# A change to a kernel

A Trainium2 kernel in raw Bass. Each change is traced through the code before it is run; then its result is given, and at the end why.

## The inputs

From the reference program:

~~~python
kernel_name = 'mk_dlrm_tower_d1_rec_r8_f0e18f'
~~~

The reference program's inputs, by name, type and shape:

~~~text
dense_ctx: float32 [512, 16]
ids: int32 [512, 50]
tbl_0: float32 [1250, 16]
tbl_1: float32 [125000, 16]
tbl_2: float32 [125000, 16]
tbl_3: float32 [125000, 16]
tbl_4: float32 [12500, 16]
tbl_5: float32 [125000, 16]
tbl_6: float32 [1000, 16]
tbl_7: float32 [1250, 16]
tbl_8: float32 [125000, 16]
tbl_9: float32 [1000, 16]
tbl_10: float32 [1000, 16]
tbl_11: float32 [125000, 16]
tbl_12: float32 [1250, 16]
tbl_13: float32 [1250, 16]
tbl_14: float32 [1250, 16]
tbl_15: float32 [125000, 16]
tbl_16: float32 [1000, 16]
tbl_17: float32 [1000, 16]
tbl_18: float32 [12500, 16]
tbl_19: float32 [125000, 16]
tbl_20: float32 [125000, 16]
tbl_21: float32 [1250, 16]
tbl_22: float32 [1250, 16]
tbl_23: float32 [12500, 16]
tbl_24: float32 [1250, 16]
tbl_25: float32 [12500, 16]
tbl_26: float32 [1000, 16]
tbl_27: float32 [1000, 16]
tbl_28: float32 [1000, 16]
tbl_29: float32 [1250, 16]
tbl_30: float32 [1250, 16]
tbl_31: float32 [125000, 16]
tbl_32: float32 [1250, 16]
tbl_33: float32 [1250, 16]
tbl_34: float32 [12500, 16]
tbl_35: float32 [12500, 16]
tbl_36: float32 [125000, 16]
tbl_37: float32 [125000, 16]
tbl_38: float32 [1250, 16]
tbl_39: float32 [1000, 16]
tbl_40: float32 [125000, 16]
tbl_41: float32 [12500, 16]
tbl_42: float32 [1000, 16]
tbl_43: float32 [12500, 16]
tbl_44: float32 [1000, 16]
tbl_45: float32 [125000, 16]
tbl_46: float32 [12500, 16]
tbl_47: float32 [1250, 16]
tbl_48: float32 [1250, 16]
tbl_49: float32 [12500, 16]
W_top1: float32 [1241, 512]
b_top1: float32 [512]
W_top2: float32 [512, 256]
b_top2: float32 [256]
W_top3: float32 [256, 1]
~~~

## The kernel

This version passes the check below.

~~~python
import itertools
from contextlib import ExitStack
import numpy as np
import concourse.bass as bass
from concourse import mybir
P = 128
B = 512
TILES = B // P
F = 50
D = 16
W = 2 * D
ROWS = [1250, 125000, 125000, 125000, 12500, 125000, 1000, 1250, 125000, 1000, 1000, 125000, 1250,
        1250, 1250, 125000, 1000, 1000, 12500, 125000, 125000, 1250, 1250, 12500, 1250, 12500, 1000,
        1000, 1000, 1250, 1250, 125000, 1250, 1250, 12500, 12500, 125000, 125000, 1250, 1000, 125000,
        12500, 1000, 12500, 1000, 125000, 12500, 1250, 1250, 12500]
R = 10
SMALL = [f for f in range(F) if ROWS[f] <= R * P]
LARGE = [f for f in range(F) if ROWS[f] > R * P]
SLOTS = SMALL + LARGE
NS = len(SMALL)
NL = len(LARGE)
H1 = 512
H2 = 256
Q = 4
QP = P // Q
SIDE = 64
HJ = QP // 2
J = HJ // 2
CH = 12
GC = CH + 1
XS = 1
YS = XS + CH
MS = YS + CH
HALF = NL // 2
UPPER = NS - 1
MID = UPPER + NS
LATE = MID + CH
COLS = LATE + CH - 1
WIDE = SIDE - 1
XB = COLS - WIDE
TAIL = 4
CUT = YS - TAIL
BC = 4
SC = 3
WC = 3 * SC
NBC = -(-NS // BC)
NWC = -(-NS // WC)
NSC = -(-NS // SC)
ROUND = 1.5 * 2 ** 23
TABLE_PARTS = [(0, SC), (SC, 3 * SC), (3 * SC, 6 * SC), (6 * SC, NS)]
def field_groups(size):
    return [(a, min(a + size, NS)) for a in range(0, NS, size)]
def build_tower(nc, quotients, ids, ids_t, extra, small, w1, w2, b2, w3, ident_in, iota_in, out, *tables):
    f32 = mybir.dt.float32
    bf16 = mybir.dt.bfloat16
    i32 = mybir.dt.int32
    ALU = mybir.AluOpType
    ACT = mybir.ActivationFunctionType
    AX = mybir.AxisListType
    ctx = ExitStack()
    with ctx:
        def sb(name, shape, dt=f32):
            return ctx.enter_context(nc.sbuf_tensor(name, shape, dt))
        def ps(name, shape):
            return ctx.enter_context(nc.psum_tensor(name, shape, f32))
        def sem(name):
            return ctx.enter_context(nc.semaphore(name))
        ids_sb = sb("ids_sb", [P, TILES, F], i32)
        ids_t_sb = sb("ids_t_sb", [NS, B], i32)
        ident = sb("ident", [P, P])
        iota = sb("iota", [P, 3 + R])
        table = sb("table", [P, NS, R * D])
        w1_sb = sb("w1_sb", [P, CH, H1])
        w2_sb = sb("w2_sb", [P, H1 // P, H2])
        b2_sb = sb("b2_sb", [1, H2])
        w3_sb = sb("w3_sb", [P, H2])
        ident_bf = sb("ident_bf", [P, P], bf16)
        quot_f = sb("quot_f", [NS, B])
        quot_t = sb("quot_t", [P, B], bf16)
        wide = sb("wide", [P, 2, NS * P], bf16)
        quot = sb("quot", [P, TILES, NS])
        rem = sb("rem", [P, TILES, NS])
        mask = sb("mask", [P, TILES, NS, R])
        onehot = sb("onehot", [P, 2, NS, P])
        square = sb("square", [P, BC * P])
        picked = sb("picked", [P, 3, SC, D, R])
        fixed = sb("fixed", [P, 2, 2 * NS - 1, W])
        moving = sb("moving", [P, TILES, MS, W])
        scols = sb("scols", [P, 2, QP, COLS])
        mcols = sb("mcols", [P, 2, QP, MS])
        blocks = sb("blocks", [P, 2, QP, MS, Q])
        z = sb("z", [P, TILES, CH, P])
        ones = sb("ones", [1, P])
        h1t = sb("h1t", [P, H1 // P, P])
        h2w = sb("h2w", [P, H2])
        y = sb("y", [P, TILES])
        gram = ps("gram", [P, Q, 512])
        p1 = ps("p1", [P, H1])
        pt = ps("pt", [P, BC * P])
        psm = ps("psm", [P, 2, 512])
        ids_loaded = sem("ids_loaded")
        ids_t_loaded = sem("ids_t_loaded")
        consts_loaded = sem("consts_loaded")
        tables_loaded = [sem(f"tables_loaded{n}") for n in range(len(TABLE_PARTS))]
        w1_loaded = sem("w1_loaded")
        w2_loaded = sem("w2_loaded")
        extra_loaded = sem("extra_loaded")
        cleared = sem("cleared")
        tail_gathered = sem("tail_gathered")
        mid_gathered = [sem(f"mid_gathered{t}") for t in range(TILES)]
        late_gathered = [sem(f"late_gathered{t}") for t in range(TILES)]
        quot_stored = sem("quot_stored")
        wide_loaded = [sem(f"wide_loaded{t}") for t in range(TILES)]
        selector_ready = sem("selector_ready")
        quot_ready = sem("quot_ready")
        ones_ready = sem("ones_ready")
        bcast_made = sem("bcast_made")
        bcast_used = sem("bcast_used")
        onehot_ready = sem("onehot_ready")
        squared = sem("squared")
        rows_made = sem("rows_made")
        rows_used = sem("rows_used")
        folded = sem("folded")
        padded = sem("padded")
        smalls_placed = sem("smalls_placed")
        small_cols = sem("small_cols")
        mid_cols = sem("mid_cols")
        late_cols = sem("late_cols")
        mid_upper = sem("mid_upper")
        late_upper = sem("late_upper")
        zeroed = [sem(f"zeroed{n}") for n in range(2)]
        cleaned = sem("cleaned")
        mid_blocks = [sem(f"mid_blocks{n}") for n in range(2)]
        late_blocks = [sem(f"late_blocks{n}") for n in range(2)]
        y_made = sem("y_made")
        x_made = sem("x_made")
        y_copied = [sem(f"y_copied{n}") for n in range(2)]
        x_copied = [sem(f"x_copied{n}") for n in range(2)]
        pair_copied = [sem(f"pair_copied{n}") for n in range(2)]
        sums_made = sem("sums_made")
        h1t_ready = sem("h1t_ready")
        tail_sums = [sem(f"tail_sums{k}") for k in range(H1 // P)]
        tail_ready = [sem(f"tail_ready{k}") for k in range(H1 // P)]
        p2_made = sem("p2_made")
        y_ready = sem("y_ready")
        stored = sem("stored")
        dve_step = sem("dve_step")
        block = ctx.enter_context(nc.Block())
        top_mask = iota[:, 2 + R:3 + R]
        def gram_out(bank, cols, j, a, b):
            g = gram[SIDE * (j // HJ):SIDE * (j // HJ) + cols, bank + j % HJ // J, 0:QP * GC]
            return g.rearrange("p (c q j) -> p c q j", c=GC, q=Q)[:, a:b, :, j % J]
        def diagonal(copy, t, q, a, b):
            return copy(blocks[QP * q:QP * (q + 1), t % 2, :, a:b, q], mcols[QP * q:QP * (q + 1), t % 2, :, a:b])
        def unload(copy, t, half, h, bank, a, b, chunk):
            g = gram[SIDE * half:SIDE * half + WIDE, bank:bank + 2, 0:QP * GC].rearrange("p n (c j) -> p c n j", c=GC)
            to = z[SIDE * h:SIDE * h + WIDE, t, chunk:chunk + (b - a) // 2, SIDE * half:SIDE * (half + 1)]
            return copy(to.rearrange("p k (n j) -> p k n j", n=2),
                        g[:, 1 + a:1 + b].rearrange("p (k h) n j -> p k h n j", h=2)[:, :, h])
        def unload_pair(copy, t, half):
            return copy(z[SIDE:SIDE + 1, t, 0, SIDE * half:SIDE * (half + 1)].rearrange("p (n j) -> p n j", n=2),
                        gram[SIDE * half:SIDE * half + 1, 0:2, 0:QP])
        def hidden_sums(t, k):
            if t < TILES - 1:
                return p1[:, P * k:P * (k + 1)]
            return (psm[:, 0, 0:P], psm[:, 1, 0:P], p1[:, 0:P], gram[:, 2, 0:P])[k]
        @block.sync
        def _(sp):
            sp.dma_start(ids_sb[:], ids).then_inc(ids_loaded, 16)
            sp.dma_start(ids_t_sb[:], ids_t).then_inc(ids_t_loaded, 16)
            sp.dma_start(iota[:], iota_in).then_inc(consts_loaded, 16)
            sp.dma_start(ident[:], ident_in).then_inc(consts_loaded, 16)
            for n, (a, b) in enumerate(TABLE_PARTS):
                sp.dma_start(table[:, a:b, :], small.rearrange("p (s c) -> p s c", s=NS)[:, a:b, :]
                             ).then_inc(tables_loaded[n], 16)
            sp.wait_ge(quot_ready, 1)
            sp.dma_start(quotients.rearrange("t (s b) -> s t b", s=NS),
                         quot_t[0:NS, :].rearrange("s (t b) -> s t b", t=TILES)).then_inc(quot_stored, 16)
            sp.wait_ge(quot_stored, 16)
            for t in range(1, 3):
                sp.dma_start(wide[:, t % 2, :], quotients[t:t + 1].to_broadcast([P, NS * P])
                             ).then_inc(wide_loaded[t], 16)
            sp.dma_start(w1_sb[:], w1.rearrange("p (c n) -> p c n", c=CH)).then_inc(w1_loaded, 16)
            for side in range(2):
                sp.dma_start(z[SIDE * side + WIDE:SIDE * (side + 1)], extra[side:side + 1]).then_inc(extra_loaded, 16)
            sp.dma_start(w2_sb[:], w2.rearrange("(k p) n -> p k n", p=P)).then_inc(w2_loaded, 16)
            sp.dma_start(b2_sb[:], b2).then_inc(w2_loaded, 16)
            sp.dma_start(w3_sb[:], w3.to_broadcast([P, H2])).then_inc(w2_loaded, 16)
            sp.wait_ge(onehot_ready, NBC + NWC)
            sp.dma_start(wide[:, 1, :], quotients[3:4].to_broadcast([P, NS * P])).then_inc(wide_loaded[3], 16)
            sp.wait_ge(y_ready, TILES)
            sp.dma_start(out.rearrange("(p t) o -> p (t o)", t=TILES), y[:]).then_inc(stored, 16)
            sp.wait_ge(stored, 16)
        @block.gpsimd
        def _(pool):
            pool.wait_ge(ids_loaded, 16)
            for t in range(TILES):
                for n in range(HALF):
                    nc.gpsimd.indirect_dma_start(
                        moving[:, t, YS + n, 0:D], None, tables[n],
                        bass.IndirectOffsetOnAxis(ap=ids_sb[:, t, NS + n:NS + n + 1], axis=0),
                    ).then_inc(mid_gathered[t], 16)
                for n in range(HALF):
                    nc.gpsimd.indirect_dma_start(
                        moving[:, t, XS + n, 0:D], None, tables[HALF + n],
                        bass.IndirectOffsetOnAxis(ap=ids_sb[:, t, NS + HALF + n:NS + HALF + n + 1], axis=0),
                    ).then_inc(tail_gathered if t == TILES - 1 and XS + n >= CUT else late_gathered[t], 16)
        @block.scalar
        def _(act):
            def zeros(shape):
                n, m = shape
                return moving[:, 0, 0, 0:D].unsqueeze(1).unsqueeze(1).to_broadcast([P, n, m, D])
            act.wait_ge(padded, 1)
            nc.scalar.copy(fixed[:, :, UPPER:, D:], zeros((2, NS))).then_inc(cleaned, 1)
            nc.scalar.copy(fixed[:, :, 0:UPPER, 0:D], zeros((2, UPPER))).then_inc(cleaned, 1)
            act.wait_ge(consts_loaded, 32)
            nc.scalar.copy(ident_bf[:], ident[:]).then_inc(selector_ready, 1)
            def onehots_first():
                for u, (a, b) in enumerate(field_groups(BC)):
                    act.wait_ge(bcast_made, u + 1)
                    if u >= 1:
                        act.wait_ge(onehot_ready, u)
                    nc.scalar.activation(square[:, 0:(b - a) * P], pt[:, 0:(b - a) * P], ACT.Square,
                                         bias=iota[:, 1 + R:2 + R]).then_inc(bcast_used, 1)
                    act.wait_ge(bcast_used, u + 1)
                    nc.scalar.activation(onehot[:, 0, a:b, :],
                                         square[:, 0:(b - a) * P].rearrange("p (f b) -> p f b", b=P),
                                         ACT.Relu, bias=1.0, scale=-1.0).then_inc(onehot_ready, 1)
            def onehots(t, u):
                a, b = field_groups(WC)[u]
                n = NWC * (t - 1) + u
                if u == 0:
                    act.wait_ge(wide_loaded[t], 16)
                    if t >= 2:
                        act.wait_ge(rows_made, NSC * (t - 1))
                nc.scalar.activation(onehot[:, t % 2, a:b, :],
                                     wide[:, t % 2, P * a:P * b].rearrange("p (f b) -> p f b", b=P), ACT.Square,
                                     bias=iota[:, 1 + R:2 + R]).then_inc(squared, 1)
                act.wait_ge(squared, n + 1)
                nc.scalar.activation(onehot[:, t % 2, a:b, :], onehot[:, t % 2, a:b, :],
                                     ACT.Relu, bias=1.0, scale=-1.0).then_inc(onehot_ready, 1)
            def place_smalls(t):
                act.wait_ge(folded, NSC * (t + 1))
                act.wait_ge(padded, 1)
                act.wait_ge(cleaned, 2)
                nc.scalar.copy(moving[:, t, YS:, D:], fixed[:, t % 2, UPPER:UPPER + CH, 0:D]).then_inc(smalls_placed, 1)
                nc.scalar.copy(moving[:, t, 0:YS, D:], fixed[:, t % 2, UPPER + CH + 1:, 0:D]).then_inc(smalls_placed, 1)
                if t >= 2:
                    act.wait_ge(small_cols, t - 1)
                nc.scalar.copy(fixed[:, t % 2, 0:UPPER, D:], fixed[:, t % 2, UPPER + 1:, 0:D]).then_inc(smalls_placed, 1)
            def raise_mid(t):
                act.wait_ge(mid_cols, t + 1)
                if t >= 2:
                    act.wait_ge(y_made, 2 * (t - 1))
                    act.wait_ge(x_made, 2 * (t - 1))
                act.wait_ge(zeroed[t % 2], 1)
                for q in range(2):
                    diagonal(nc.scalar.copy, t, q, YS, MS).then_inc(mid_blocks[0], 1)
                nc.scalar.activation(scols[:, t % 2, :, MID:LATE], mcols[:, t % 2, :, YS:], ACT.Copy,
                                     scale=top_mask).then_inc(mid_upper, 1)
            def raise_late(t, a, b):
                n = t + (2 if a else 1)
                act.wait_ge(late_cols, n)
                for q in range(2):
                    diagonal(nc.scalar.copy, t, q, a, b).then_inc(late_blocks[0], 1)
                first, last = max(a, XS), min(b, YS - 1)
                if a:
                    act.wait_ge(x_made, 2 * n - 2)
                nc.scalar.activation(scols[:, t % 2, :, LATE + first - XS:LATE + last - XS],
                                     mcols[:, t % 2, :, first:last], ACT.Copy, scale=top_mask).then_inc(late_upper, 1)
            def unload_y(t):
                act.wait_ge(y_made, 2 * (t + 1))
                for h in range(2):
                    unload(nc.scalar.copy, t, 0, h, 2, 0, CH, 0).then_inc(y_copied[0], 1)
            def unload_x(t, a, b):
                act.wait_ge(x_made, 2 * (t + (2 if a else 1)))
                for h in range(2):
                    unload(nc.scalar.copy, t, 0, h, 0, a, b, (CH + a) // 2).then_inc(x_copied[0], 1)
                if not a:
                    act.wait_ge(y_copied[0], 2 * (t + 1))
                    unload_pair(nc.scalar.copy, t, 0).then_inc(pair_copied[0], 1)
            def hidden(t):
                act.wait_ge(sums_made, t + 1)
                if t >= 1:
                    act.wait_ge(p2_made, t)
                nc.scalar.activation(h1t[:], p1[:].rearrange("p (k b) -> p k b", b=P), ACT.Relu).then_inc(h1t_ready, 1)
            def hidden_part(k):
                act.wait_ge(tail_sums[k], 1)
                if k == 0:
                    act.wait_ge(p2_made, TILES - 1)
                nc.scalar.activation(h1t[:, k, :], hidden_sums(TILES - 1, k), ACT.Relu).then_inc(tail_ready[k], 1)
            onehots_first()
            for u in range(NWC):
                onehots(1, u)
            place_smalls(0)
            raise_mid(0)
            unload_y(0)
            onehots(2, 0)
            raise_late(0, 0, YS)
            place_smalls(1)
            unload_x(0, 0, CH)
            onehots(2, 1)
            onehots(2, 2)
            nc.scalar.copy(blocks[:, 1].rearrange("p j s q -> p (j s q)").rearrange("p (n m d) -> p n m d", m=2, d=D),
                           zeros((QP * MS * Q // (2 * D), 2))).then_inc(zeroed[1], 1)
            raise_mid(1)
            unload_y(1)
            hidden(0)
            onehots(3, 0)
            place_smalls(2)
            raise_late(1, 0, YS)
            onehots(3, 1)
            unload_x(1, 0, CH)
            onehots(3, 2)
            raise_mid(2)
            hidden(1)
            unload_y(2)
            place_smalls(3)
            raise_late(2, 0, YS)
            unload_x(2, 0, CH)
            hidden(2)
            raise_mid(3)
            unload_y(3)
            raise_late(3, 0, CUT)
            unload_x(3, 0, CH - TAIL)
            raise_late(3, CUT, YS)
            unload_x(3, CH - TAIL, CH)
            hidden_part(0)
            hidden_part(2)
        @block.vector
        def _(dve):
            steps = [0]
            def step(ins):
                steps[0] += 1
                ins.then_inc(dve_step, 1)
                dve.wait_ge(dve_step, steps[0])
            nc.vector.memset(moving[:, :, 0, 0:D], 0.0).then_inc(padded, 1)
            nc.vector.memset(ones[:], 1.0).then_inc(ones_ready, 1)
            step(nc.vector.memset(quot_t[:], 0.0))
            nc.vector.memset(blocks[:, 0], 0.0).then_inc(zeroed[0], 1)
            dve.wait_ge(ids_t_loaded, 16)
            step(nc.vector.tensor_scalar(quot_f[:], ids_t_sb[:], -(R - 1) / 2, 1.0 / R, ALU.add, ALU.mult))
            nc.vector.tensor_scalar(quot_t[0:NS, :], quot_f[:], ROUND, -ROUND, ALU.add, ALU.add).then_inc(quot_ready, 1)
            dve.wait_ge(ids_loaded, 16)
            step(nc.vector.tensor_scalar(quot[:], ids_sb[:, :, 0:NS], -(R - 1) / 2, 1.0 / R, ALU.add, ALU.mult))
            step(nc.vector.tensor_scalar(quot[:], quot[:], ROUND, -ROUND, ALU.add, ALU.add))
            step(nc.vector.scalar_tensor_tensor(rem[:], quot[:], -float(R), ids_sb[:, :, 0:NS],
                                                ALU.mult, ALU.add))
            for r in range(R):
                ins = nc.vector.tensor_scalar(mask[:, :, :, r], rem[:], float(r), None, ALU.is_equal)
            step(ins)
            def fold(t, u):
                m = NSC * t + u
                a, b = field_groups(SC)[u]
                dve.wait_ge(rows_used, m + 1)
                if t >= 2 and u == 0:
                    dve.wait_ge(smalls_placed, 3 * (t - 1))
                nc.vector.tensor_reduce(fixed[:, t % 2, UPPER + a:UPPER + b, 0:D], picked[:, m % 3, 0:b - a], AX.X,
                                        ALU.add).then_inc(folded, 1)
            def pick(t, u):
                m = NSC * t + u
                a, b = field_groups(SC)[u]
                k = b - a
                dve.wait_ge(rows_made, m + 1)
                if m >= 3:
                    dve.wait_ge(folded, m - 2)
                nc.vector.tensor_tensor(picked[:, m % 3, 0:k],
                                        psm[:, m % 2, 0:k * R * D].rearrange("p (f r d) -> p f d r", r=R, d=D),
                                        mask[:, t, a:b, :].unsqueeze(2).to_broadcast([P, k, D, R]),
                                        ALU.mult).then_inc(rows_used, 1)
            def smalls(t, first, last):
                for u in range(first, last):
                    pick(t, u)
                    fold(t, u)
            def turn_smalls(t):
                dve.wait_ge(cleaned, 2)
                dve.wait_ge(smalls_placed, 3 * (t + 1))
                if t >= 2:
                    dve.wait_ge(y_made, 2 * (t - 1))
                    dve.wait_ge(x_made, 2 * (t - 1))
                nc.vector.transpose(scols[:, t % 2, :, 0:MID].rearrange("p j s -> p s j"),
                                    fixed[:, t % 2]).then_inc(small_cols, 1)
            def turn_mid(t):
                dve.wait_ge(mid_gathered[t], 16 * HALF)
                nc.vector.transpose(mcols[:, t % 2, :, YS:].rearrange("p j s -> p s j"),
                                    moving[:, t, YS:]).then_inc(mid_cols, 1)
                dve.wait_ge(zeroed[t % 2], 1)
                dve.wait_ge(mid_cols, t + 1)
                for q in range(2, Q):
                    diagonal(nc.vector.tensor_copy, t, q, YS, MS).then_inc(mid_blocks[1], 1)
            def turn_late(t, a, b):
                if a:
                    dve.wait_ge(tail_gathered, 16 * (b - a))
                else:
                    dve.wait_ge(late_gathered[t], 16 * (b - XS))
                nc.vector.transpose(mcols[:, t % 2, :, a:b].rearrange("p j s -> p s j"),
                                    moving[:, t, a:b]).then_inc(late_cols, 1)
                dve.wait_ge(late_cols, t + (2 if a else 1))
                for q in range(2, Q):
                    diagonal(nc.vector.tensor_copy, t, q, a, b).then_inc(late_blocks[1], 1)
            def unload_y(t):
                dve.wait_ge(y_made, 2 * (t + 1))
                for h in range(2):
                    unload(nc.vector.tensor_copy, t, 1, h, 2, 0, CH, 0).then_inc(y_copied[1], 1)
            def unload_x(t, a, b):
                dve.wait_ge(x_made, 2 * (t + (2 if a else 1)))
                for h in range(2):
                    unload(nc.vector.tensor_copy, t, 1, h, 0, a, b, (CH + a) // 2).then_inc(x_copied[1], 1)
                if not a:
                    dve.wait_ge(y_copied[1], 2 * (t + 1))
                    unload_pair(nc.vector.tensor_copy, t, 1).then_inc(pair_copied[1], 1)
            def hidden_part(k):
                dve.wait_ge(tail_sums[k], 1)
                dve.wait_ge(p2_made, TILES - 1)
                nc.vector.tensor_scalar(h1t[:, k, :], hidden_sums(TILES - 1, k), 0.0, None,
                                        ALU.max).then_inc(tail_ready[k], 1)
            def last_layer(t):
                if t == 0:
                    dve.wait_ge(w2_loaded, 48)
                dve.wait_ge(p2_made, t + 1)
                nc.vector.scalar_tensor_tensor(h2w[:], pt[:, H2 * (t % 2):H2 * (t % 2 + 1)], 0.0, w3_sb[:],
                                               ALU.max, ALU.mult, accum_out=y[:, t:t + 1]).then_inc(y_ready, 1)
            smalls(0, 0, NSC)
            smalls(1, 0, 1)
            turn_smalls(0)
            turn_mid(0)
            smalls(1, 1, 4)
            unload_y(0)
            smalls(1, 4, 6)
            turn_late(0, 0, YS)
            smalls(1, 6, NSC)
            turn_smalls(1)
            unload_x(0, 0, CH)
            smalls(2, 0, 3)
            turn_mid(1)
            smalls(2, 3, 5)
            unload_y(1)
            smalls(2, 5, 8)
            turn_late(1, 0, YS)
            smalls(2, 8, NSC)
            turn_smalls(2)
            unload_x(1, 0, CH)
            smalls(3, 0, 3)
            last_layer(0)
            turn_mid(2)
            smalls(3, 3, 5)
            unload_y(2)
            smalls(3, 5, NSC)
            turn_smalls(3)
            last_layer(1)
            turn_late(2, 0, YS)
            unload_x(2, 0, CH)
            dve.wait_ge(x_made, 4)
            nc.vector.memset(scols[:, 1, :, LATE + CUT - XS:], 0.0).then_inc(cleared, 1)
            turn_mid(3)
            last_layer(2)
            unload_y(3)
            turn_late(3, 0, CUT)
            unload_x(3, 0, CH - TAIL)
            turn_late(3, CUT, YS)
            unload_x(3, CH - TAIL, CH)
            hidden_part(1)
            hidden_part(3)
            last_layer(3)
        @block.tensor
        def _(pe):
            def broadcast(u):
                a, b = field_groups(BC)[u]
                if u >= 1:
                    pe.wait_ge(bcast_used, u)
                for f in range(a, b):
                    ins = nc.tensor.matmul(pt[:, (f - a) * P:(f - a + 1) * P], ident_bf[:, f:f + 1].to_broadcast([P, P]),
                                           quot_t[:, 0:P], start=True, stop=True)
                ins.then_inc(bcast_made, 1)
            def select(t, u):
                m = NSC * t + u
                a, b = field_groups(SC)[u]
                if m >= 2:
                    pe.wait_ge(rows_used, m - 1)
                pe.wait_ge(onehot_ready, -(-b // BC) if t == 0 else NBC + NWC * (t - 1) + -(-b // WC))
                for n, piece in enumerate(TABLE_PARTS):
                    if t == 0 and a == piece[0]:
                        pe.wait_ge(tables_loaded[n], 16)
                for f in range(a, b):
                    ins = nc.tensor.matmul(psm[:, m % 2, (f - a) * R * D:(f - a + 1) * R * D],
                                           onehot[:, t % 2, f, :], table[:, f, :], start=True, stop=True)
                ins.then_inc(rows_made, 1)
            def product_y(t):
                pe.wait_ge(small_cols, t + 1)
                pe.wait_ge(mid_upper, t + 1)
                for n in range(2):
                    pe.wait_ge(mid_blocks[n], 2 * (t + 1))
                    if t >= 1:
                        pe.wait_ge(y_copied[n], 2 * t)
                for j in range(HJ):
                    for half in range(2):
                        g = HJ * half + j
                        ins = nc.tensor.matmul(gram_out(2, WIDE, g, 1, GC), scols[:, t % 2, g, 0:WIDE],
                                               blocks[:, t % 2, g, YS:, :], start=True, stop=True)
                        if j == HJ - 1:
                            ins.then_inc(y_made, 1)
            def product_x(t, a, b):
                n = t + (2 if a else 1)
                pe.wait_ge(late_upper, n)
                if t == TILES - 1 and not a:
                    pe.wait_ge(cleared, 1)
                for half in range(2):
                    pe.wait_ge(late_blocks[half], 2 * n)
                    if t >= 1:
                        pe.wait_ge(x_copied[half], 2 * (n - 1))
                        pe.wait_ge(pair_copied[half], t + (1 if a else 0))
                for j in range(HJ):
                    for half in range(2):
                        g = HJ * half + j
                        ins = nc.tensor.matmul(gram_out(0, WIDE, g, a, b), scols[:, t % 2, g, XB:],
                                               blocks[:, t % 2, g, a:b, :], start=True, stop=True)
                        if j == HJ - 1:
                            ins.then_inc(x_made, 1)
            def chunk_sum(t, c, k, first, last):
                return nc.tensor.matmul(hidden_sums(t, k), w1_sb[:, c, P * k:P * (k + 1)], z[:, t, c, :],
                                        start=first, stop=last)
            def first_layer(t):
                for n in range(2):
                    pe.wait_ge(y_copied[n], 2 * (t + 1))
                if t == 0:
                    pe.wait_ge(w1_loaded, 16)
                    pe.wait_ge(extra_loaded, 32)
                else:
                    pe.wait_ge(h1t_ready, t)
                half = CH // 2
                whole = CH if t < TILES - 1 else CH - TAIL // 2
                order = [*range(1, half), 0, *range(half, CH)]
                for n, c in enumerate(order[:whole]):
                    if c == 0:
                        for side in range(2):
                            pe.wait_ge(pair_copied[side], t + 1)
                            pe.wait_ge(x_copied[side], 2 * (t + 1))
                    if n == 0 and whole == CH:
                        nc.tensor.matmul(p1[:], quot_t[SIDE:SIDE + 1, 0:P], quot_t[SIDE:SIDE + 1, :],
                                         start=True, stop=False)
                    for k in range(H1 // P):
                        ins = chunk_sum(t, c, k, n == 0 and whole < CH, n == CH - 1 and k == H1 // P - 1)
                    if n == CH - 1:
                        ins.then_inc(sums_made, 1)
                    yield
                for k in range(H1 // P if whole < CH else 0):
                    if k == 0:
                        for side in range(2):
                            pe.wait_ge(x_copied[side], 2 * (t + 2))
                    for c in order[whole:]:
                        ins = chunk_sum(t, c, k, False, c == CH - 1)
                    ins.then_inc(tail_sums[k], 1)
                yield
            def chunks(layer, count):
                for _ in range(count):
                    next(layer)
            def second_layer(t):
                if t == 0:
                    pe.wait_ge(w2_loaded, 48)
                    pe.wait_ge(bcast_used, NBC)
                if t >= 2:
                    pe.wait_ge(y_ready, t - 1)
                sums = pt[:, H2 * (t % 2):H2 * (t % 2 + 1)]
                nc.tensor.matmul(sums, ones[:], b2_sb[:], start=True, stop=False)
                if t < TILES - 1:
                    pe.wait_ge(h1t_ready, t + 1)
                for k in range(H1 // P):
                    if t == TILES - 1:
                        pe.wait_ge(tail_ready[k], 1)
                    ins = nc.tensor.matmul(sums, h1t[:, k, :], w2_sb[:, k, :],
                                           start=False, stop=(k == H1 // P - 1))
                ins.then_inc(p2_made, 1)
            def selections(t, first, last):
                for u in range(first, last):
                    select(t, u)
            pe.wait_ge(selector_ready, 1)
            pe.wait_ge(quot_ready, 1)
            pe.wait_ge(consts_loaded, 32)
            pe.wait_ge(ones_ready, 1)
            broadcast(0)
            broadcast(1)
            select(0, 0)
            broadcast(2)
            select(0, 1)
            broadcast(3)
            select(0, 2)
            broadcast(4)
            selections(0, 3, 5)
            broadcast(5)
            select(0, 5)
            broadcast(6)
            selections(0, 6, NSC)
            selections(1, 0, 4)
            product_y(0)
            selections(1, 4, 7)
            layer0 = first_layer(0)
            chunks(layer0, 2)
            select(1, 7)
            chunks(layer0, 1)
            select(1, 8)
            chunks(layer0, 2)
            product_x(0, 0, YS)
            selections(2, 0, 3)
            chunks(layer0, 2)
            select(2, 3)
            chunks(layer0, 2)
            select(2, 4)
            chunks(layer0, 2)
            product_y(1)
            chunks(layer0, 1)
            select(2, 5)
            layer1 = first_layer(1)
            chunks(layer1, 1)
            select(2, 6)
            chunks(layer1, 1)
            second_layer(0)
            select(2, 7)
            chunks(layer1, 2)
            select(2, 8)
            chunks(layer1, 1)
            product_x(1, 0, YS)
            select(3, 0)
            chunks(layer1, 2)
            select(3, 1)
            chunks(layer1, 1)
            select(3, 2)
            chunks(layer1, 2)
            select(3, 3)
            chunks(layer1, 1)
            select(3, 4)
            chunks(layer1, 1)
            product_y(2)
            second_layer(1)
            selections(3, 5, 7)
            layer2 = first_layer(2)
            chunks(layer2, 1)
            select(3, 7)
            chunks(layer2, 2)
            select(3, 8)
            chunks(layer2, 2)
            product_x(2, 0, YS)
            chunks(layer2, 7)
            second_layer(2)
            product_y(3)
            layer3 = first_layer(3)
            chunks(layer3, 5)
            product_x(3, 0, CUT)
            chunks(layer3, 2)
            product_x(3, CUT, YS)
            chunks(layer3, 4)
            second_layer(3)
def pair_index(i, j):
    return i * (2 * F - i - 1) // 2 + j - i - 1
def weight_rows():
    pairs = F * (F - 1) // 2
    bias, zero = pairs + D, pairs + D + 1
    rows = np.full((P, CH), zero)
    fixed = ([(i, False) for i in range(1, NS)] + [(i, True) for i in range(NS)] + [(i, True) for i in range(NS, F - 1)])
    for first, slots, chunk in ((0, range(YS, MS), 0), (XB, range(XS, YS), CH // 2)):
        for p in range(WIDE):
            i, up = fixed[first + p]
            for n, s in enumerate(slots):
                if up:
                    j = NS + s - YS if s >= YS else NS + HALF + s - XS
                else:
                    j = s - YS if s >= YS else CH + 1 + s
                if (j < i) if not up and s >= YS else (i < j):
                    rows[SIDE * (n % 2) + p, chunk + n // 2] = pair_index(*sorted((SLOTS[i], SLOTS[j])))
    rows[SIDE, 0] = pair_index(*sorted((SLOTS[CH], SLOTS[CH + 1])))
    rows[WIDE] = pairs + np.arange(CH)
    rows[P - 1, :D - CH + 1] = np.append(pairs + np.arange(CH, D), bias)
    return rows
def kernel(**inputs):
    import concourse.bacc as bacc
    from concourse.bass_utils import run_bass_kernel_spmd
    a = {k: np.asarray(v) for k, v in inputs.items()}
    w1 = np.concatenate([a["W_top1"], a["b_top1"][None], np.zeros((1, H1), np.float32)])
    order = np.arange(P).reshape(Q, Q, J).transpose(1, 0, 2).reshape(P)
    ids = a["ids"][:, SLOTS].reshape(P, TILES, F)[order]
    packed = [np.concatenate([a[f"tbl_{f}"].reshape(-1, R * D),
                              np.zeros((P - ROWS[f] // R, R * D), np.float32)]) for f in SMALL]
    dense = np.concatenate([a["dense_ctx"].reshape(P, TILES, D).transpose(2, 1, 0), np.ones((1, TILES, P), np.float32),
                            np.zeros((2 * CH - D - 1, TILES, P), np.float32)])
    arrays = {
        "ids": ids.reshape(P, TILES * F),
        "ids_t": ids[:, :, :NS].transpose(2, 1, 0).reshape(NS, B),
        "extra": dense.reshape(2, CH, TILES, P).transpose(0, 2, 1, 3).reshape(2, TILES * CH * P),
        "small": np.stack(packed, 1).reshape(P, NS * R * D),
        "w1": w1[weight_rows()].reshape(P, CH * H1),
        "w2": a["W_top2"],
        "b2": a["b_top2"][None],
        "w3": a["W_top3"].reshape(1, H2),
        "ident": np.eye(P, dtype=np.float32),
        "iota": np.concatenate([np.arange(P)[:, None], np.tile(np.arange(R), (P, 1)), -np.arange(P)[:, None],
                                (np.arange(P)[:, None] % W < D)], 1).astype(np.float32),
    }
    arrays = {f"in_{name}": np.ascontiguousarray(x) for name, x in arrays.items()}
    nc = bacc.Bacc("TRN2", target_bir_lowering=False, num_devices=1)
    args = []
    for name, x in arrays.items():
        args.append(nc.dram_tensor(name, x.shape, mybir.dt.from_np(x.dtype), kind="ExternalInput").ap())
    out = nc.dram_tensor("y_out", (B, 1), mybir.dt.float32, kind="ExternalOutput").ap()
    tabs = []
    for f in LARGE:
        arrays[f"tbl_{f}"] = x = np.ascontiguousarray(a[f"tbl_{f}"])
        tabs.append(nc.dram_tensor(f"tbl_{f}", x.shape, mybir.dt.from_np(x.dtype), kind="ExternalInput").ap())
    args[2] = args[2].rearrange("p (t c b) -> p t c b", c=CH, t=TILES)
    args[0] = args[0].rearrange("p (t f) -> p t f", t=TILES)
    quotients = nc.dram_tensor("quotients", (TILES, NS * P), mybir.dt.bfloat16, kind="Internal").ap()
    build_tower(nc, quotients, *args, out, *tabs)
    return run_bass_kernel_spmd(nc, [arrays], core_ids=[0]).results[0]["y_out"]
~~~

## The check

Each version is built for the chip and then run in the instruction-level simulator with its race detector on. The run must end, and the outputs must be finite and agree with the reference within bounds. A version can fail by a data race, a semaphore race, a deadlock, NaN or inf, wrong values, a read of memory that it has not written, or a refusal by the build. The simulator fills memory that was never written with NaN and refuses most reads of bytes that still belong to an earlier tile.

## Change 1, to the kernel above

~~~diff
--- before.py
+++ after.py
@@ -38,7 +38,7 @@
 COLS = LATE + CH - 1
 WIDE = SIDE - 1
 XB = COLS - WIDE
-TAIL = 4
+TAIL = 6
 CUT = YS - TAIL
 BC = 4
 SC = 3
@@ -122,7 +122,8 @@
         rows_used = sem("rows_used")
         folded = sem("folded")
         padded = sem("padded")
-        smalls_placed = sem("smalls_placed")
+        lower_placed = sem("lower_placed")
+        shifted = sem("shifted")
         small_cols = sem("small_cols")
         mid_cols = sem("mid_cols")
         late_cols = sem("late_cols")
@@ -239,33 +240,45 @@
                 act.wait_ge(squared, n + 1)
                 nc.scalar.activation(onehot[:, t % 2, a:b, :], onehot[:, t % 2, a:b, :],
                                      ACT.Relu, bias=1.0, scale=-1.0).then_inc(onehot_ready, 1)
-            def place_smalls(t):
+            def place_lower(t):
                 act.wait_ge(folded, NSC * (t + 1))
                 act.wait_ge(padded, 1)
+                nc.scalar.copy(moving[:, t, YS:, D:], fixed[:, t % 2, UPPER:UPPER + CH, 0:D]).then_inc(lower_placed, 1)
+                nc.scalar.copy(moving[:, t, 0:YS, D:], fixed[:, t % 2, UPPER + CH + 1:, 0:D]).then_inc(lower_placed, 1)
+            def shift(t):
+                act.wait_ge(folded, NSC * (t + 1))
                 act.wait_ge(cleaned, 2)
-                nc.scalar.copy(moving[:, t, YS:, D:], fixed[:, t % 2, UPPER:UPPER + CH, 0:D]).then_inc(smalls_placed, 1)
-                nc.scalar.copy(moving[:, t, 0:YS, D:], fixed[:, t % 2, UPPER + CH + 1:, 0:D]).then_inc(smalls_placed, 1)
                 if t >= 2:
                     act.wait_ge(small_cols, t - 1)
-                nc.scalar.copy(fixed[:, t % 2, 0:UPPER, D:], fixed[:, t % 2, UPPER + 1:, 0:D]).then_inc(smalls_placed, 1)
+                nc.scalar.copy(fixed[:, t % 2, 0:UPPER, D:], fixed[:, t % 2, UPPER + 1:, 0:D]).then_inc(shifted, 1)
+            def spread_mid(t):
+                act.wait_ge(mid_cols, t + 1)
+                if t >= 2:
+                    act.wait_ge(y_made, 2 * (t - 1))
+                act.wait_ge(zeroed[t % 2], 1)
+                for q in range(2):
+                    diagonal(nc.scalar.copy, t, q, YS, MS).then_inc(mid_blocks[0], 1)
             def raise_mid(t):
                 act.wait_ge(mid_cols, t + 1)
                 if t >= 2:
                     act.wait_ge(y_made, 2 * (t - 1))
+                    act.wait_ge(x_made, 2 * (t - 1))
+                nc.scalar.activation(scols[:, t % 2, :, MID:LATE], mcols[:, t % 2, :, YS:], ACT.Copy,
+                                     scale=top_mask).then_inc(mid_upper, 1)
+            def spread_late(t, a, b):
+                act.wait_ge(late_cols, t + (2 if a else 1))
+                if t >= 2:
                     act.wait_ge(x_made, 2 * (t - 1))
                 act.wait_ge(zeroed[t % 2], 1)
                 for q in range(2):
-                    diagonal(nc.scalar.copy, t, q, YS, MS).then_inc(mid_blocks[0], 1)
-                nc.scalar.activation(scols[:, t % 2, :, MID:LATE], mcols[:, t % 2, :, YS:], ACT.Copy,
-                                     scale=top_mask).then_inc(mid_upper, 1)
+                    diagonal(nc.scalar.copy, t, q, a, b).then_inc(late_blocks[0], 1)
             def raise_late(t, a, b):
-                n = t + (2 if a else 1)
-                act.wait_ge(late_cols, n)
-                for q in range(2):
-                    diagonal(nc.scalar.copy, t, q, a, b).then_inc(late_blocks[0], 1)
+                act.wait_ge(late_cols, t + (2 if a else 1))
+                if a:
+                    act.wait_ge(x_made, 2 * (t + 1))
+                elif t >= 2:
+                    act.wait_ge(x_made, 2 * (t - 1))
                 first, last = max(a, XS), min(b, YS - 1)
-                if a:
-                    act.wait_ge(x_made, 2 * n - 2)
                 nc.scalar.activation(scols[:, t % 2, :, LATE + first - XS:LATE + last - XS],
                                      mcols[:, t % 2, :, first:last], ACT.Copy, scale=top_mask).then_inc(late_upper, 1)
             def unload_y(t):
@@ -290,40 +303,54 @@
                     act.wait_ge(p2_made, TILES - 1)
                 nc.scalar.activation(h1t[:, k, :], hidden_sums(TILES - 1, k), ACT.Relu).then_inc(tail_ready[k], 1)
             onehots_first()
-            for u in range(NWC):
-                onehots(1, u)
-            place_smalls(0)
-            raise_mid(0)
-            unload_y(0)
+            onehots(1, 0)
+            onehots(1, 1)
+            onehots(1, 2)
+            place_lower(0)
+            shift(0)
             onehots(2, 0)
-            raise_late(0, 0, YS)
-            place_smalls(1)
-            unload_x(0, 0, CH)
-            onehots(2, 1)
-            onehots(2, 2)
             nc.scalar.copy(blocks[:, 1].rearrange("p j s q -> p (j s q)").rearrange("p (n m d) -> p n m d", m=2, d=D),
                            zeros((QP * MS * Q // (2 * D), 2))).then_inc(zeroed[1], 1)
+            onehots(2, 1)
+            spread_mid(0)
+            raise_mid(0)
+            raise_late(0, 0, YS)
+            onehots(2, 2)
+            spread_late(0, 0, YS)
+            unload_y(0)
+            shift(1)
+            onehots(3, 0)
+            place_lower(1)
+            unload_x(0, 0, CH)
+            onehots(3, 1)
+            onehots(3, 2)
             raise_mid(1)
+            spread_mid(1)
+            hidden(0)
             unload_y(1)
-            hidden(0)
-            onehots(3, 0)
-            place_smalls(2)
+            shift(2)
+            spread_late(1, 0, YS)
             raise_late(1, 0, YS)
-            onehots(3, 1)
+            place_lower(2)
             unload_x(1, 0, CH)
-            onehots(3, 2)
+            spread_mid(2)
             raise_mid(2)
+            shift(3)
+            place_lower(3)
             hidden(1)
             unload_y(2)
-            place_smalls(3)
+            spread_late(2, 0, YS)
             raise_late(2, 0, YS)
             unload_x(2, 0, CH)
+            raise_mid(3)
+            spread_mid(3)
             hidden(2)
-            raise_mid(3)
             unload_y(3)
+            spread_late(3, 0, CUT)
             raise_late(3, 0, CUT)
             unload_x(3, 0, CH - TAIL)
             raise_late(3, CUT, YS)
+            spread_late(3, CUT, YS)
             unload_x(3, CH - TAIL, CH)
             hidden_part(0)
             hidden_part(2)
@@ -354,7 +381,8 @@
                 a, b = field_groups(SC)[u]
                 dve.wait_ge(rows_used, m + 1)
                 if t >= 2 and u == 0:
-                    dve.wait_ge(smalls_placed, 3 * (t - 1))
+                    dve.wait_ge(lower_placed, 2 * (t - 1))
+                    dve.wait_ge(shifted, t - 1)
                 nc.vector.tensor_reduce(fixed[:, t % 2, UPPER + a:UPPER + b, 0:D], picked[:, m % 3, 0:b - a], AX.X,
                                         ALU.add).then_inc(folded, 1)
             def pick(t, u):
@@ -368,34 +396,51 @@
                                         psm[:, m % 2, 0:k * R * D].rearrange("p (f r d) -> p f d r", r=R, d=D),
                                         mask[:, t, a:b, :].unsqueeze(2).to_broadcast([P, k, D, R]),
                                         ALU.mult).then_inc(rows_used, 1)
-            def smalls(t, first, last):
+            def picks(t, first, last):
                 for u in range(first, last):
                     pick(t, u)
+            def folds(t, first, last):
+                for u in range(first, last):
                     fold(t, u)
             def turn_smalls(t):
                 dve.wait_ge(cleaned, 2)
-                dve.wait_ge(smalls_placed, 3 * (t + 1))
+                dve.wait_ge(shifted, t + 1)
                 if t >= 2:
                     dve.wait_ge(y_made, 2 * (t - 1))
                     dve.wait_ge(x_made, 2 * (t - 1))
                 nc.vector.transpose(scols[:, t % 2, :, 0:MID].rearrange("p j s -> p s j"),
                                     fixed[:, t % 2]).then_inc(small_cols, 1)
             def turn_mid(t):
+                dve.wait_ge(lower_placed, 2 * t + 1)
                 dve.wait_ge(mid_gathered[t], 16 * HALF)
+                if t >= 2:
+                    dve.wait_ge(mid_upper, t - 1)
+                    dve.wait_ge(mid_blocks[0], 2 * (t - 1))
                 nc.vector.transpose(mcols[:, t % 2, :, YS:].rearrange("p j s -> p s j"),
                                     moving[:, t, YS:]).then_inc(mid_cols, 1)
+            def spread_mid(t):
                 dve.wait_ge(zeroed[t % 2], 1)
                 dve.wait_ge(mid_cols, t + 1)
+                if t >= 2:
+                    dve.wait_ge(y_made, 2 * (t - 1))
                 for q in range(2, Q):
                     diagonal(nc.vector.tensor_copy, t, q, YS, MS).then_inc(mid_blocks[1], 1)
             def turn_late(t, a, b):
+                dve.wait_ge(lower_placed, 2 * (t + 1))
                 if a:
                     dve.wait_ge(tail_gathered, 16 * (b - a))
                 else:
                     dve.wait_ge(late_gathered[t], 16 * (b - XS))
+                if t >= 2 and not a:
+                    dve.wait_ge(late_upper, t - 1)
+                    dve.wait_ge(late_blocks[0], 2 * (t - 1))
                 nc.vector.transpose(mcols[:, t % 2, :, a:b].rearrange("p j s -> p s j"),
                                     moving[:, t, a:b]).then_inc(late_cols, 1)
+            def spread_late(t, a, b):
+                dve.wait_ge(zeroed[t % 2], 1)
                 dve.wait_ge(late_cols, t + (2 if a else 1))
+                if t >= 2:
+                    dve.wait_ge(x_made, 2 * (t - 1))
                 for q in range(2, Q):
                     diagonal(nc.vector.tensor_copy, t, q, a, b).then_inc(late_blocks[1], 1)
             def unload_y(t):
@@ -420,44 +465,92 @@
                 dve.wait_ge(p2_made, t + 1)
                 nc.vector.scalar_tensor_tensor(h2w[:], pt[:, H2 * (t % 2):H2 * (t % 2 + 1)], 0.0, w3_sb[:],
                                                ALU.max, ALU.mult, accum_out=y[:, t:t + 1]).then_inc(y_ready, 1)
-            smalls(0, 0, NSC)
-            smalls(1, 0, 1)
+            for u in range(5):
+                pick(0, u)
+                fold(0, u)
+            picks(0, 5, 7)
+            folds(0, 5, 7)
+            picks(0, 7, NSC)
+            pick(1, 0)
+            fold(0, 7)
+            pick(1, 1)
+            fold(0, 8)
+            pick(1, 2)
+            fold(1, 0)
             turn_smalls(0)
+            fold(1, 1)
             turn_mid(0)
-            smalls(1, 1, 4)
+            fold(1, 2)
+            picks(1, 3, 5)
+            spread_mid(0)
+            folds(1, 3, 5)
+            turn_late(0, 0, YS)
+            picks(1, 5, 7)
+            fold(1, 5)
+            spread_late(0, 0, YS)
+            pick(1, 7)
+            folds(1, 6, 8)
+            pick(1, 8)
             unload_y(0)
-            smalls(1, 4, 6)
-            turn_late(0, 0, YS)
-            smalls(1, 6, NSC)
+            fold(1, 8)
+            picks(2, 0, 2)
+            unload_x(0, 0, CH)
+            fold(2, 0)
+            pick(2, 2)
+            fold(2, 1)
             turn_smalls(1)
-            unload_x(0, 0, CH)
-            smalls(2, 0, 3)
+            fold(2, 2)
+            pick(2, 3)
+            fold(2, 3)
             turn_mid(1)
-            smalls(2, 3, 5)
+            picks(2, 4, 7)
+            fold(2, 4)
+            pick(2, 7)
+            fold(2, 5)
+            pick(2, 8)
+            fold(2, 6)
+            spread_mid(1)
+            fold(2, 7)
+            pick(3, 0)
+            fold(2, 8)
             unload_y(1)
-            smalls(2, 5, 8)
+            fold(3, 0)
             turn_late(1, 0, YS)
-            smalls(2, 8, NSC)
+            for u in range(1, 3):
+                pick(3, u)
+                fold(3, u)
             turn_smalls(2)
+            pick(3, 3)
+            spread_late(1, 0, YS)
+            last_layer(0)
+            fold(3, 3)
+            picks(3, 4, 6)
+            fold(3, 4)
             unload_x(1, 0, CH)
-            smalls(3, 0, 3)
-            last_layer(0)
             turn_mid(2)
-            smalls(3, 3, 5)
+            spread_mid(2)
+            fold(3, 5)
+            pick(3, 6)
+            fold(3, 6)
+            picks(3, 7, NSC)
+            folds(3, 7, NSC)
             unload_y(2)
-            smalls(3, 5, NSC)
+            turn_late(2, 0, YS)
             turn_smalls(3)
-            last_layer(1)
-            turn_late(2, 0, YS)
+            spread_late(2, 0, YS)
             unload_x(2, 0, CH)
             dve.wait_ge(x_made, 4)
             nc.vector.memset(scols[:, 1, :, LATE + CUT - XS:], 0.0).then_inc(cleared, 1)
             turn_mid(3)
-            last_layer(2)
+            spread_mid(3)
             unload_y(3)
             turn_late(3, 0, CUT)
+            spread_late(3, 0, CUT)
             unload_x(3, 0, CH - TAIL)
+            last_layer(1)
             turn_late(3, CUT, YS)
+            spread_late(3, CUT, YS)
+            last_layer(2)
             unload_x(3, CH - TAIL, CH)
             hidden_part(1)
             hidden_part(3)
@@ -554,15 +647,19 @@
             def chunks(layer, count):
                 for _ in range(count):
                     next(layer)
-            def second_layer(t):
+            def second_sums(t):
+                return pt[:, H2 * (t % 2):H2 * (t % 2 + 1)]
+            def second_bias(t):
                 if t == 0:
                     pe.wait_ge(w2_loaded, 48)
                     pe.wait_ge(bcast_used, NBC)
                 if t >= 2:
                     pe.wait_ge(y_ready, t - 1)
-                sums = pt[:, H2 * (t % 2):H2 * (t % 2 + 1)]
-                nc.tensor.matmul(sums, ones[:], b2_sb[:], start=True, stop=False)
+                nc.tensor.matmul(second_sums(t), ones[:], b2_sb[:], start=True, stop=False)
+            def second_layer(t):
+                sums = second_sums(t)
                 if t < TILES - 1:
+                    second_bias(t)
                     pe.wait_ge(h1t_ready, t + 1)
                 for k in range(H1 // P):
                     if t == TILES - 1:
@@ -579,75 +676,56 @@
             pe.wait_ge(ones_ready, 1)
             broadcast(0)
             broadcast(1)
-            select(0, 0)
-            broadcast(2)
-            select(0, 1)
-            broadcast(3)
-            select(0, 2)
-            broadcast(4)
-            selections(0, 3, 5)
-            broadcast(5)
-            select(0, 5)
-            broadcast(6)
-            selections(0, 6, NSC)
-            selections(1, 0, 4)
+            for u in range(5):
+                select(0, u)
+                broadcast(u + 2)
+            selections(0, 5, NSC)
+            selections(1, 0, 7)
             product_y(0)
-            selections(1, 4, 7)
+            selections(1, 7, NSC)
+            select(2, 0)
+            product_x(0, 0, YS)
+            selections(2, 1, 3)
             layer0 = first_layer(0)
-            chunks(layer0, 2)
-            select(1, 7)
+            chunks(layer0, 4)
+            selections(2, 3, 5)
+            chunks(layer0, 3)
+            for u in range(5, NSC):
+                select(2, u)
+                chunks(layer0, 1)
+            select(3, 0)
             chunks(layer0, 1)
-            select(1, 8)
-            chunks(layer0, 2)
-            product_x(0, 0, YS)
-            selections(2, 0, 3)
-            chunks(layer0, 2)
-            select(2, 3)
-            chunks(layer0, 2)
-            select(2, 4)
-            chunks(layer0, 2)
             product_y(1)
-            chunks(layer0, 1)
-            select(2, 5)
+            select(3, 1)
+            second_layer(0)
+            select(3, 2)
             layer1 = first_layer(1)
+            chunks(layer1, 4)
+            selections(3, 3, 6)
+            product_x(1, 0, YS)
             chunks(layer1, 1)
-            select(2, 6)
+            select(3, 6)
             chunks(layer1, 1)
-            second_layer(0)
-            select(2, 7)
-            chunks(layer1, 2)
-            select(2, 8)
+            select(3, 7)
             chunks(layer1, 1)
-            product_x(1, 0, YS)
-            select(3, 0)
-            chunks(layer1, 2)
-            select(3, 1)
-            chunks(layer1, 1)
-            select(3, 2)
-            chunks(layer1, 2)
-            select(3, 3)
-            chunks(layer1, 1)
-            select(3, 4)
-            chunks(layer1, 1)
+            select(3, 8)
+            chunks(layer1, 5)
             product_y(2)
             second_layer(1)
-            selections(3, 5, 7)
             layer2 = first_layer(2)
-            chunks(layer2, 1)
-            select(3, 7)
-            chunks(layer2, 2)
-            select(3, 8)
-            chunks(layer2, 2)
+            chunks(layer2, 5)
             product_x(2, 0, YS)
             chunks(layer2, 7)
+            product_y(3)
             second_layer(2)
-            product_y(3)
             layer3 = first_layer(3)
-            chunks(layer3, 5)
+            chunks(layer3, 3)
             product_x(3, 0, CUT)
             chunks(layer3, 2)
+            second_bias(3)
+            chunks(layer3, 3)
             product_x(3, CUT, YS)
-            chunks(layer3, 4)
+            chunks(layer3, 2)
             second_layer(3)
 def pair_index(i, j):
     return i * (2 * F - i - 1) // 2 + j - i - 1
~~~

### Trace

1. Hunks in order.
- `TAIL` 4→6: `CUT` = 13−6 = 7; tile 3 splits into slots 0:7 and 7:13.
- `smalls_placed` becomes `lower_placed` (2 per tile) and `shifted` (1 per tile).
- ScalarE helpers split: `place_lower`, `shift`, `spread_mid`/`raise_mid`, `spread_late`/`raise_late`; they touch `moving`, `fixed`, `blocks`, `scols`.
- ScalarE program reordered.
- `fold` waits on the new semaphores.
- VectorE: `picks`/`folds`, `turn_*` with new waits, `spread_*`.
- VectorE program reordered (`picked` has 3 slots, `psm` 2 banks).
- `second_bias` split out (`pt`, one bank).
- TensorE program reordered.

2. Constants: NS = 25, NL = 24 would give 49, but F = 50. Rows ≤ 1280, by tens of fields: 1250, 1000, 1250, 1000 (4); 1000, 1250, 1250, 1250, 1000, 1000 (10); 1250, 1250, 1250, 1000, 1000, 1000, 1250 (17); 1250, 1250, 1250, 1250, 1000 (22); 1000, 1000, 1250, 1250 (26). So NS = 26, NL = 24, HALF = 12, NSC = 9, NWC = 3, NBC = 7.

3. `picked` slot reuse. `pick` waits `folded >= m-2` and writes slot m%3. In tile 2, `picks(2, 4, 7)` covers m = 22, 23, 24, needing `folded` 20, 21, 22. Earlier on VectorE stand folds up to `fold(2, 3)`, m = 21, count 22. Met. After `fold(2, 4)` the count is 23; `pick(2, 7)` (m = 25) needs 23, `pick(2, 8)` needs 24 after `fold(2, 5)`, `pick(3, 0)` (m = 27) needs 25 and has 26. `pick(1, 0)`, m = 9, needs 7 after `folds(0, 5, 7)`. `pick(1, 7)`, m = 16, needs 14 and has 15. `picks(3, 4, 6)`: m = 32 needs 30, has 31. No pick waits on a later fold.

4. Does `first_layer(0)` block TensorE? Its order is chunks 1..5, 0, 6..11. `chunks(layer0, 4)` needs `y_copied` 2 on both sides, from `unload_y(0)`. ScalarE reaches it after `spread_late(0)`, which needs only `turn_late(0)`. `product_y(0)` follows `selections(1, 0, 7)`: `select(1, 6)`, m = 15, needs `rows_used` 14 (`pick(1, 4)`), which precedes `spread_mid(0)` on VectorE. `product_x(0)` follows `select(2, 0)`, which needs `pick(1, 7)`, `onehots(2, 0)`; all available. `select(2, 2)`, m = 20, needs `pick(2, 0)`; VectorE runs it after `unload_y(0)`. `picks(2, 0, 2)` needs `select(2, 1)`, after `product_x(0)`, whose inputs come earlier. No cycle.

5. `onehots(3, 0)` waits `wide_loaded[3]` and `rows_made >= 18`. SP reloads `wide[:, 1]` after `onehot_ready >= 10`, end of tile 1. Tile 2's groups need `onehot_ready` 11..13, all before `unload_y(0)`. ScalarE `unload_x(0)` follows `place_lower(1)` (`folded` 18, `fold(1, 8)`), and TensorE needs it at chunk 0, after `selections(2, 3, 5)`. `select(2, 4)`, m = 22, needs `pick(2, 2)`, after VectorE `unload_x(0)`. That chain resolves.

6. Tile 1/2 boundary. VectorE `spread_mid(1)` follows `pick(2, 8)`, needing `select(2, 8)`, before `product_y(1)`. `select(3, 0)` needs `pick(2, 7)`. `pick(3, 0)` precedes `unload_y(1)`, and `select(3, 0)` precedes `product_y(1)`. `second_layer(0)` needs `hidden(0)`, which ScalarE runs after `spread_mid(1)`. `select(3, 2)` needs `pick(3, 0)`. `selections(3, 3, 6)`: m = 32 needs `pick(3, 3)`, after `turn_smalls(2)`, which waits `shifted` 3 and `x_made` 2. `shift(2)` needs `folded` 27 (`fold(2, 8)`) and follows `unload_y(1)`. All reachable. `picks(3, 4, 6)` precede `unload_x(1)` and their selects precede `product_x(1)`. `select(3, 7)`, m = 34, needs `pick(3, 5)`; the next chunk after `chunks(layer1, 4)` is chunk 5, then `select(3, 6)`, then chunk 0 waiting on VectorE `unload_x(1)`, which needs only `product_x(1)`. Closed.

7. Tile 2/3. ScalarE `shift(3)` waits `folded` 36 before `hidden(1)` and `unload_y(2)`. `folds(3, 7, 9)` need `select(3, 8)`, which comes before `product_y(2)`; `select(3, 8)` needs `pick(3, 6)`, after `spread_mid(2)`. Reachable. `turn_smalls(3)` waits `x_made` 4, done.

8. `second_layer(2)` waits `y_ready >= 1` only; `last_layer(0)` gave it early. It writes `pt[:, 0:256]`. `pt` is `[P, 512]` fp32, a single bank. Where is `last_layer(1)`? It now stands after VectorE `unload_x(3, 0, 6)` and reads `pt[:, 256:512]`. TensorE order: `second_layer(1)`, …, `second_layer(2)`, `product_x(3, 0, CUT)`. `unload_x(3, 0, ..)` waits `x_made >= 8`, so `last_layer(1)` follows that `product_x`, and matmuls complete in program order, so `second_layer(2)` has finished. Its `start=True` clears bits only; tile 1's data stays readable. During `last_layer(1)` TensorE runs two chunks, then `second_bias(3)` waits `y_ready >= 2`, which is `last_layer(1)`. Ordered.

9. `second_bias(3)` against `last_layer(2)`. The bias matmul writes `pt[:, 256:512]`; `last_layer(2)` reads `pt[:, 0:256]`, waiting only `p2_made >= 3`. It follows `turn_late(3, 7, 13)` and `spread_late`, which wait `tail_gathered`, `lower_placed`, `late_cols`, `zeroed`, `x_made >= 4`. None of these comes from after `second_bias(3)`; the first such wait is `x_made >= 10` in the next `unload_x`. In the other direction `second_bias(3)` waits only `y_ready >= 2`. The Trainium skill, PSUM page, states that two engines on one bank and quadrant collide even at disjoint columns. Both span 128 partitions. Nothing orders this write and read.

10. How did the passing code order the same pairs? There `second_layer(3)` came after `product_x(3, CUT)`, needing `turn_late(3)`, after `last_layer(2)`; `second_layer(1)` followed `product_y(2)`, after `turn_mid(2)` behind `last_layer(0)`. So an increment from a later VectorE instruction stood in each chain. In the new code `last_layer(0)` against `second_layer(1)` keeps that form (`spread_mid(2)` → `product_y(2)`). The pair in step 9 has no chain at all.

11. Tile 3 chunk count: `whole` = 9; 3+2+3 = 8 chunks, then `product_x(3, CUT)`, then 2 more: the ninth and the tail. Order 1..5, 0, 6, 7, 8; the first `unload_x` covers chunks 6..8 with (b−a)/2 = 3. The sixth chunk (0) waits `x_copied` 8, after `product_x(3, 0, CUT)`. Group k = 3 accumulates in `gram[:, 2]`, bank 2, after `y_copied` 8; `product_x` uses banks 0–1. Groups 0–1 reuse `psm` after `pick(3, 8)`, which precedes `unload_y(3)` on VectorE. The tail reads chunks 9..11 after `x_copied` 10.

12. Tail gathers: XS+n ≥ 7 gives 6 DMAs, 96 = 16·6; `late_gathered[3]` gets 6, waited 16·(7−1). The memset `scols[:, 1, :, LATE+6:]` follows `x_made` 4 and tile 1's `raise_late`, which `product_x(1)` consumed. The second `raise_late(3)` waits `x_made >= 8`.

13. `lower_placed >= 2t+1` is met by the first of two ScalarE copies, strict FIFO, the one writing `moving[:, t, YS:]`. `h2w` is rewritten by `last_layer(1)` and `last_layer(2)` with a `late_cols` wait between. `hidden(2)` waits `p2_made` 2 and `sums_made` 3; tile 3 writes `p1` after `h1t_ready` 3.

14. Forecast: no deadlock and no count error was found. The unordered pair of step 9, the `second_bias(3)` write and the `last_layer(2)` read in the single `pt` bank, is missing an edge on every schedule and should be reported as a PSUM bank conflict. A pass would need the detector to judge by bytes or by actual overlap in time, since the columns are disjoint.

Verdict before the run: it fails with a data race (chance of passing: 42 in 100).

### Result

The version failed with a data race.

~~~text
PsumBankConflict: PSUM bank conflict (core 0): DVE READ(pt) and the earlier PE WRITE(pt) both use PSUM bank 5, partitions 0-31, and nothing orders them: the earlier instruction is PE instruction #569 and engine DVE is only synchronized with PE instructions through #560.
Prior Instruction I-1672 :  PE Matmult wait:S[y_ready]>=2 out=[dt.float32@pt_set+256:[[512, 128], [1, 256]]] in=[dt.float32@b2_sb_set:[[256, 1], [1, 256]], dt.float32@ones_set:[[128, 1], [1, 128]]] start_tensor_calc=True stop_tensor_calc=False tile_size=(32, 128) tile_position=(0, 0) 
Current Instruction I-927 : DVE TensorScalarPtr wait:S[p2_made]>=3 out=[dt.float32@h2w_set:[[256, 128], [1, 256]], dt.float32@y_set+2:[[4, 128], [1, 1]]] in=[dt.float32@pt_set:[[512, 128], [1, 256]], 0, dt.float32@w3_sb_set:[[256, 128], [1, 256]]] op0=AluOpType.max reverse0=False op1=AluOpType.mult reverse1=False apply_transpose=False is_tensor_scalar_addr=False is_scalar_tensor_tensor=True is_tensor_tensor_scan=False negate_second_output=False  update:S[y_ready]++1
~~~

## Trying a fix

Step 9 found it. PE #569, `wait:S[y_ready]>=2`, writes `pt_set+256`; I-927, waiting `S[p2_made]>=3`, reads `pt_set` in the same bank 5, while DVE knows PE only through #560. For tile 3 the bias must count `last_layer(2)`, the third `y_ready`.

~~~diff
--- before.py
+++ after.py
@@ -655,5 +655,5 @@
                     pe.wait_ge(bcast_used, NBC)
                 if t >= 2:
-                    pe.wait_ge(y_ready, t - 1)
+                    pe.wait_ge(y_ready, t if t == TILES - 1 else t - 1)
                 nc.tensor.matmul(second_sums(t), ones[:], b2_sb[:], start=True, stop=False)
             def second_layer(t):
~~~

`second_bias(3)` now waits for `y_ready` 3, so it follows the read in `last_layer(2)`. That read needs `p2_made` 3 and the tail gathers, all obtainable before `product_x(3, CUT, YS)`, so no cycle arises. Tile 2 keeps count 1, because `last_layer(1)` comes only after `x_made` 8 and a count of 2 there would deadlock. The remaining risk is another fault later in tile 3 that this one hid; the counts traced there agree. Chance of passing: 88 in 100.

The patched version passed the check.

The run confirms that `y_ready` 3 orders the pair and that no second fault or deadlock shows; the patched version was not run on a chip. It cures the fault. It gives up overlap: `last_layer(2)` stands behind `turn_late(3, CUT, YS)`, so the bias and the next three chunks wait for the tail gathers; `last_layer(2)` could move up.

## Why change 1 failed

The Trainium skill's PSUM page gives the deciding rule: two engines may not be unordered on one bank and quadrant, even at disjoint columns.

The wait `y_ready >= t - 1` also stands in the passing kernel. There the tile 3 bias followed `product_x(3, CUT, YS)`, which waits on VectorE increments issued after `last_layer(2)`.

On a chip, an overlap in time raises `PSUM_COLLISION` and can corrupt the read, by the PSUM page (not run).

The trace in hindsight. Step 9 decided it. Three steps overstate "only", none affecting the outcome. Step 4, "needs only `turn_late(0)`": ScalarE's `spread_late` also waits `zeroed[0] >= 1`. Step 6, "needs only `product_x(1)`": VectorE's `unload_x(1, 0, CH)` also waits `y_copied[1] >= 4`. Step 8, "waits `y_ready >= 1` only": `second_layer(2)` also waits `h1t_ready >= 3`. The result settles the doubt in step 14: between two engines in PSUM the detector judges by bank and partitions and by missing order, not by bytes. The trace named no second fault, and the patched version showed none.

To carry over. When a matmul into one half of a single-bank PSUM tile is hoisted, check that a semaphore orders it against the other engine's read of the other half, not only against the previous reader of its own half.
